# A change to a kernel

A Trainium2 kernel in raw Bass. Each change is traced through the code before it is run; then its result is given, and at the end why.

## The inputs

The reference program's inputs, by name, type and shape:

~~~text
x: float32 [128, 32, 128]
ctx_2048: float32 [128, 257, 256]
mask_BxS2_if0: int32 [128, 257]
L0_xattn_Wq: float32 [128, 1024]
L0_xattn_Wkv: float32 [256, 2048]
L0_xattn_null_kv: float32 [2, 64]
L0_xattn_Wout: float32 [1024, 128]
L0_xattn_ln_scale: float32 [128]
L0_xattn_ln_bias: float32 [128]
L0_attn_Wq: float32 [128, 128]
L0_attn_bq: float32 [128]
L0_attn_Wk: float32 [128, 128]
L0_attn_bk: float32 [128]
L0_attn_Wv: float32 [128, 128]
L0_attn_bv: float32 [128]
L0_attn_Wo: float32 [128, 128]
L0_attn_bo: float32 [128]
L0_attn_temperature: float32 []
L0_attn_landmark_idx: int32 [64]
L0_ffn_w_router: float32 [8, 128]
L0_ffn_w_up: float32 [8, 512, 128]
L0_ffn_b_up: float32 [8, 512]
L0_ffn_w_down: float32 [8, 128, 512]
L0_ffn_b_down: float32 [8, 128]
L1_xattn_W_in: float32 [128, 128]
L1_xattn_b_in: float32 [128]
L1_xattn_g_res: float32 [128]
L1_xattn_g_init: float32 [256]
L1_attn_in_proj_w: float32 [512, 128]
L1_attn_conv_weight: float32 [256, 4]
L1_attn_conv_bias: float32 [256]
L1_attn_A_log: float32 [16]
L1_attn_D: float32 [256]
L1_attn_delta_w: float32 [16, 256]
L1_attn_delta_b: float32 [16]
L1_attn_B_w: float32 [16, 256]
L1_attn_C_w: float32 [16, 256]
L1_attn_out_proj_w: float32 [128, 256]
L1_ffn_scale: float32 [128]
L1_ffn_gate_w: float32 [16, 128]
L1_ffn_gate_b: float32 [16]
L1_ffn_mlp1_w: float32 [16, 256, 128]
L1_ffn_mlp1_b: float32 [16, 256]
L1_ffn_mlp2_w: float32 [16, 128, 128]
L1_ffn_mlp2_b: float32 [16, 128]
L2_xattn_w_qkv: float32 [384, 128]
L2_xattn_w_proj: float32 [128, 128]
L2_xattn_b_proj: float32 [128]
L2_attn_ln1_w: float32 [128]
L2_attn_ln1_b: float32 [128]
L2_attn_ln2_w: float32 [128]
L2_attn_ln2_b: float32 [128]
L2_attn_Wr: float32 [128, 128]
L2_attn_Wk: float32 [128, 128]
L2_attn_Wv: float32 [128, 128]
L2_attn_Wo: float32 [128, 128]
L2_attn_decay: float32 [128]
L2_attn_u: float32 [128]
L2_attn_Wfk: float32 [512, 128]
L2_attn_Wfv: float32 [128, 512]
L2_attn_Wfr: float32 [128, 128]
L2_ffn_in_proj_w: float32 [384, 128]
L2_ffn_in_proj_b: float32 [384]
L2_ffn_out_w: float32 [128, 128]
L2_ffn_out_b: float32 [128]
L2_ffn_ln1_g: float32 [128]
L2_ffn_ln1_b: float32 [128]
L2_ffn_router_w: float32 [8, 128]
L2_ffn_router_b: float32 [8]
L2_ffn_w1: float32 [8, 128, 128]
L2_ffn_b1: float32 [8, 128]
L2_ffn_w2: float32 [8, 128, 128]
L2_ffn_b2: float32 [8, 128]
L2_ffn_ln2_g: float32 [128]
L2_ffn_ln2_b: float32 [128]
L3_xattn_W_in: float32 [128, 128]
L3_xattn_b_in: float32 [128]
L3_xattn_g_res: float32 [128]
L3_xattn_g_init: float32 [256]
L3_attn_W_qkv: float32 [384, 128]
L3_attn_W_out: float32 [128, 128]
L3_attn_b_out: float32 [128]
L3_attn_rel_emb: float32 [257, 16]
L3_ffn_W1: float32 [512, 128]
L3_ffn_b1: float32 [512]
L3_ffn_W2: float32 [128, 512]
L3_ffn_b2: float32 [128]
~~~

## The kernel

This version passes the check below. Parts that the changes do not touch are left out, as marked.

~~~python
from contextlib import ExitStack
import numpy as np
import concourse.bass as bass
from concourse import mybir
ALU = mybir.AluOpType
ACT = mybir.ActivationFunctionType
F32 = mybir.dt.float32
I32 = mybir.dt.int32
AX = mybir.AxisListType.X
ds = bass.ds
B, S, D = 128, 32, 128
TOK = B * S
P = 128
TILES = TOK // P
BT = P // S
CHUNK = 512
TC = CHUNK // P
CHUNKS = TOK // CHUNK
BC = CHUNK // S
KEYS = 257
C = 256
H16 = 16
DH = 8
# ... lines 24 to 28 left out
class Chain:
    def __init__(self, eng, sem, base=0, per=None):
        self.eng, self.sem, self.base, self.per, self.n = eng, sem, base, per, 0
    def __call__(self, ins):
        self.n += 1
        ins.then_inc(self.sem, 1)
        self.eng.wait_ge(self.sem, self.base + self.n)
    def done(self):
        assert self.per is None or self.n == self.per, f"chain {self.sem} has {self.n} links, not {self.per}"
# ... lines 38 to 41 left out
    def sem(self, name):
        self.sems.append(self.nc.alloc_semaphore(name=name))
        return self.sems[-1]
# ... lines 45 to 59 left out
    def sb(name, shape, dt=F32):
        return ctx.enter_context(nc.sbuf_tensor(name, list(shape), dt))
# ... lines 62 to 64 left out
def bcast(ap, axis, n):
    ap = ap.unsqueeze(axis)
    shape = list(ap.shape)
    shape[axis] = n
    return ap.broadcast_to(shape)
# ... lines 70 to 76 left out
        sb, ps = buffers(nc, ctx)
# ... lines 78 to 80 left out
        sums = sb(f"{name}_sums", [P, TILES])
# ... lines 82 to 89 left out
        rows = sb(f"{name}_rows", [P, 2, D])
        xn = sb(f"{name}_xn", [P, BANKS, TC, D])
        psT = ps(f"{name}_psT", [P, BANKS, CHUNK])
        loaded = k.sem(f"{name}_loaded")
        warmed = k.sem(f"{name}_warmed")
        stats_done = k.sem(f"{name}_stats_done")
        link = k.sem(f"{name}_link")
# ... lines 97 to 106 left out
        stored = [k.sem(f"{name}_stored{c}") for c in range(CHUNKS)]
# ... lines 108 to 114 left out
        rstd, scale = rs[:, 0], rs[:, 1 if twice else 0]
# ... lines 116 to 128 left out
            def _(sp):
                if by_rows:
                    sp.dma_start(rows[:, 0, :], k.a[gain].unsqueeze(0).broadcast_to([P, D])).then_inc(loaded, 16)
                    sp.dma_start(rows[:, 1, :], k.a[bias].unsqueeze(0).broadcast_to([P, D])).then_inc(loaded, 16)
                elif gain:
                    sp.dma_start(cols[:, 0:1], k.a[gain].unsqueeze(1)).then_inc(loaded, 16)
                    if bias:
                        sp.dma_start(cols[:, 1:2], k.a[bias].unsqueeze(1)).then_inc(loaded, 16)
                if fetch:
                    fetch(sp)
# ... lines 139 to 323 left out
                def _(pe):
                    for c in range(CHUNKS):
                        if whole:
                            pe.wait_ge(finished, c + 1)
                        else:
                            pe.wait_ge(applied[c], TC)
                        if c >= BANKS:
                            pe.wait_ge(stored[c - BANKS], 1)
                        for t in range(TC):
                            mm = pe.transpose(psT[:, c % BANKS, t * P:(t + 1) * P], rows_out(c)[:, t], k.ident[:])
                        mm.then_inc(turned, 1)
def route(v, ln, logits, tri, gt, eq, rank, mask, top, experts):
    other = bcast(logits, 2, experts)
    own = bcast(logits, 3, experts)
# ... lines 338 to 349 left out
    SLOTS = 8
# ... lines 351 to 355 left out
        sb, ps = buffers(nc, ctx)
# ... lines 357 to 379 left out
        loaded = k.sem(f"{name}_loaded")
# ... lines 381 to 410 left out
        link = k.sem(f"{name}_link")
# ... lines 412 to 567 left out
        sb, ps = buffers(nc, ctx)
        w = sb(f"{name}_w", [P, D])
        b_row = sb(f"{name}_b_row", [P, D])
        g_row = sb(f"{name}_g_row", [P, D])
        xs = sb(f"{name}_xs", [P, 2, CHUNK])
        patch = sb(f"{name}_patch", [P, 2, TC, D])
        loaded = k.sem(f"{name}_loaded")
# ... lines 575 to 592 left out
            def _(act):
                act.sem_inc(xs_ready, FREE)
                with act.Fori(0, CHUNKS // 2) as i:
                    for b in range(2):
                        c = i * 2 + b
                        act.wait_ge(projected, c + 1)
                        act.activation(xs[:, b, :], k.XT[:, ds(c * CHUNK, CHUNK)], ACT.Copy).then_inc(xs_ready, 1)
            @block.tensor
            def _(pe):
                pe.sem_inc(projected, FREE)
                pe.wait_ge(loaded, 48)
                with pe.Fori(0, CHUNKS // 2) as i:
                    for b in range(2):
                        c = i * 2 + b
                        pe.wait_ge(xs_ready, c + 1 + FREE)
                        pe.wait_ge(added, c + 1)
                        for t in range(TC):
                            mm = pe.matmul(psP[:, b, t * P:(t + 1) * P], xs[:, b, t * P:(t + 1) * P], w[:],
                                           start=True, stop=True)
                        mm.then_inc(projected, 1)
# ... lines 613 to 627 left out
            def _(v):
                v.sem_inc(added, FREE)
                with v.Fori(0, CHUNKS // 2) as i:
                    for b in range(2):
                        c = i * 2 + b
                        v.wait_ge(patch_ready, c + 1)
                        v.wait_ge(projected, c + 1 + FREE)
                        rows = patch[:, b].rearrange("p t d -> p (t d)")
                        v.tensor_tensor(rows, rows, psP[:, b], ALU.add).then_inc(summed, 1)
                        v.wait_ge(summed, c + 1)
                        at = k.X[:, ds(c * CHUNK, CHUNK)]
                        v.tensor_tensor(at, at, rows, ALU.add).then_inc(added, 1)
# ... lines 640 to 642 left out
    G = 4
    HALVES = CHUNKS // G
    with ctx:
        sb, ps = buffers(nc, ctx)
# ... lines 647 to 654 left out
        w_out = sb("m_w_out", [P, 2, D])
        ones = sb("m_ones", [P, P])
# ... lines 657 to 668 left out
        loaded = k.sem("m_loaded")
# ... lines 670 to 677 left out
        ones_set = k.sem("m_ones_set")
# ... lines 679 to 697 left out
        link = k.sem("m_link")
# ... lines 699 to 702 left out
            def _(g):
                g.memset(ones[:], 1.0).then_inc(ones_set, 1)
# ... lines 705 to 885 left out
        sb, ps = buffers(nc, ctx)
# ... lines 887 to 890 left out
        b_row = sb(f"{name}_b_row", [P, D])
# ... lines 892 to 899 left out
        loaded = k.sem(f"{name}_loaded")
# ... lines 901 to 914 left out
        sums_ready = k.sem(f"{name}_sums_ready")
        sums_spread = k.sem(f"{name}_sums_spread")
        weights_ready = k.sem(f"{name}_weights_ready")
        link = k.sem(f"{name}_link")
# ... lines 919 to 932 left out
            def _(g):
                if ternary:
                    g.memset(mean[:], 1.0 / (N * P * D)).then_inc(mean_set, 1)
                if gated:
                    with g.Fori(0, CHUNKS // 2) as i:
                        for b in range(2):
                            c = i * 2 + b
                            g.wait_ge(down_done, c + 1)
                            for n in range(N):
                                g.wait_ge(relu_done, c * N + n + 1)
                                g.tensor_tensor(hT[:, b, n], relu[:, n], relu[:, n],
                                                ALU.mult).then_inc(hidden_ready, 1)
# ... lines 945 to 1040 left out
        sb, ps = buffers(nc, ctx)
        w_rkv = sb("r_w_rkv", [P, 3, D])
        w_out = sb("r_w_out", [P, D])
# ... lines 1044 to 1069 left out
        loaded = k.sem("r_loaded")
# ... lines 1071 to 1181 left out
            def _(g):
                def add(j):
                    g.wait_ge(h_added, j + 1)
                    at = k.X[:, j * CHUNK:(j + 1) * CHUNK]
                    g.tensor_tensor(at, at, k.H[:, j * CHUNK:(j + 1) * CHUNK], ALU.add).then_inc(x_added, 1)
                g.memset(f1[:, :, :, 0:1], 0.0).then_inc(firsts_set, 1)
                g.memset(f2[:, :, :, 0:1], 1.0).then_inc(firsts_set, 1)
                g.memset(e2[:, :, :, 0:1], 1.0).then_inc(firsts_set, 1)
                g.memset(past[:, :, 0:1], 0.0).then_inc(firsts_set, 1)
                g.memset(low[:, :, :, 0:1], 1.0).then_inc(firsts_set, 1)
                for j in range(CHUNKS):
                    add(j)
# ... lines 1194 to 1298 left out
    G = 4
    V = DH + 1
    W = TC * G * S
    with ctx:
        sb, ps = buffers(nc, ctx)
        w_qk = sb("a_w_qk", [P, 2, D])
        w_v = sb("a_w_v", [P, D])
        w_out = sb("a_w_out", [P, D])
        b_row = sb("a_b_row", [P, D])
        bias = sb("a_bias", [P, G, G * S])
        own_head = sb("a_own_head", [P, G])
        own_batch = sb("a_own_batch", [P, G])
# ... lines 1311 to 1317 left out
        pt = sb("a_pt", [P, G, TC, G, S])
# ... lines 1319 to 1321 left out
        loaded = k.sem("a_loaded")
# ... lines 1323 to 1345 left out
        ones_set = k.sem("a_ones_set")
        context_done = k.sem("a_context_done")
# ... lines 1348 to 1517 left out
        sb, ps = buffers(nc, ctx)
        w = sb(f"{name}_w", [P, D])
        b_row = sb(f"{name}_b_row", [P, D])
        xs = sb(f"{name}_xs", [P, 2, CHUNK])
        rows = sb(f"{name}_rows", [P, 2, TC, D])
        psP = ps(f"{name}_psP", [P, 2, CHUNK])
        loaded = k.sem(f"{name}_loaded")
# ... lines 1525 to 1531 left out
            def _(sp):
                sp.dma_start(w[:], k.a[w_name]).then_inc(loaded, 16)
                sp.dma_start(b_row[:], k.a[b_name].partition_broadcast(P)).then_inc(loaded, 16)
            @block.scalar
            def _(act):
                with act.Fori(0, CHUNKS // 2) as i:
                    for b in range(2):
                        c = i * 2 + b
                        act.wait_ge(projected, c + 1)
                        act.activation(xs[:, b, :], k.XT[:, ds(c * CHUNK, CHUNK)], ACT.Copy).then_inc(xs_ready, 1)
            @block.tensor
            def _(pe):
                pe.sem_inc(projected, FREE)
                pe.wait_ge(loaded, 32)
                with pe.Fori(0, CHUNKS // 2) as i:
                    for b in range(2):
                        c = i * 2 + b
                        pe.wait_ge(xs_ready, c + 1)
                        pe.wait_ge(added, c + 1)
                        for t in range(TC):
                            mm = pe.matmul(psP[:, b, t * P:(t + 1) * P], xs[:, b, t * P:(t + 1) * P], w[:],
                                           start=True, stop=True)
                        mm.then_inc(projected, 1)
# ... lines 1555 to 1567 left out
def batch_attention(k):
    nc = k.nc
    ctx = Stage(k)
    G = 4
    VS = 4
    HALF = H16 // 2
    with ctx:
        sb, ps = buffers(nc, ctx)
# ... lines 1576 to 1589 left out
        pt = sb("b_pt", [P, H16, P])
        rec = sb("b_rec", [P, P])
        loaded = k.sem("b_loaded")
        def fetch(sp):
# ... lines 1594 to 1606 left out
        consts_set = k.sem("b_consts_set")
# ... lines 1608 to 1620 left out
        context_done = k.sem("b_context_done")
        inverted = k.sem("b_inverted")
        stored = k.sem("b_stored")
        with nc.Block() as block:
# ... lines 1625 to 1661 left out
            def _(pe):
# ... lines 1663 to 1683 left out
                def turn(s, slot, fresh):
# ... lines 1685 to 1725 left out
            def _(act):
# ... lines 1727 to 1737 left out
                def turn(s):
# ... lines 1739 to 1802 left out
def layer2_xattn(k):
    nc = k.nc
    ctx = Stage(k)
    G = 4
# ... lines 1807 to 1810 left out
    KT = 3
    SC = 4
    Q_AT, K_AT, OUT_AT = 9, 10, 3
    with ctx:
        sb, ps = buffers(nc, ctx)
# ... lines 1816 to 1818 left out
        b_row = sb("x_b_row", [P, D])
# ... lines 1820 to 1832 left out
        pt = sb("x_pt", [P, 2, KT, CHUNK])
        om = sb("x_om", [P, G, S])
        ot = sb("x_ot", [P, 2, P])
        loaded = k.sem("x_loaded")
        def fetch(sp):
# ... lines 1838 to 1865 left out
        context_done = k.sem("x_context_done")
# ... lines 1867 to 1873 left out
        with nc.Block() as block:
            @block.sync
            def _(sp):
                sp.wait_ge(cleared, 2)
                def load(m, slot, fresh):
# ... lines 1879 to 1899 left out
            def _(g):
# ... lines 1901 to 1911 left out
                def scale(n, slot):
# ... lines 1913 to 1937 left out
            def _(pe):
# ... lines 1939 to 1966 left out
                def turn(n, c, t):
# ... lines 1968 to 2112 left out
            def _(v):
# ... lines 2114 to 2129 left out
                def copy(n, c, first):
                    v.wait_ge(turned, n * KT + 1)
                    if not (first and c < 2):
                        v.wait_ge(context_done, n - 1)
                    v.tensor_copy(pt[:, c % 2, 0], psT[:, c * KT % 2]).then_inc(turn_read[0], 1)
                def pick(n, c, first):
                    q, j = c // G, c % G
                    v.wait_ge(context_done, n + 1)
# ... lines 2138 to 2143 left out
                    v.tensor_reduce(ot[:, q % 2, j * S:(j + 1) * S], om[:].rearrange("p q i -> p i q"),
                                    AX, ALU.add).then_inc(picked, 1)
                def invert(n, slot):
                    v.wait_ge(exp_done, (n + 1) * G)
                    v.reciprocal(rec[:, slot], sm[:, slot]).then_inc(inverted, 1)
# ... lines 2149 to 2178 left out
                copy(B - 1, BC - 1, False)
                pick(B - 2, BC - 2, False)
                pick(B - 1, BC - 1, False)
                add(CHUNKS, NG - 1)
def layer0_attn(k):
    nc = k.nc
    G = 4
# ... lines 2186 to 2191 stand in the diff
    q_dram = nc.dram_tensor("l_q_dram", (CHUNKS, P, G * CHUNK), F32).ap()
    k.dr_dram = nc.dram_tensor("dp_rows_dram", (P, TOK), F32).ap()
    ctx = Stage(k)
# ... lines 2195 to 2220 stand in the diff
    ctx = Stage(k)
    with ctx:
        sb, ps = buffers(nc, ctx)
# ... lines 2224 to 2229 left out
        own_batch = sb("l_own_batch", [P, G])
# ... lines 2231 to 2233 left out
        lk = sb("l_lk", [P, 4, CHUNK])
# ... lines 2235 to 2237 left out
        norm = sb("l_norm", [P, TC, 2, H16])
        dist = sb("l_dist", [P, 3, G, TC * G, S])
# ... lines 2240 to 2252 stand in the diff
        psR = ps("l_psR", [P, 2, CHUNK])
        consts_set = k.sem("l_consts_set")
        in_done = k.sem("l_in_done")
# ... lines 2256 to 2279 left out
        with nc.Block() as block:
            @block.sync
            def _(sp):
# ... lines 2283 to 2289 left out
                for i in range(CHUNKS):
# ... lines 2291 to 2308 left out
                    sp.dma_start(q_dram[i], turn[:].rearrange("p r w j -> p (r w j)")).then_inc(q_stored, 16)
# ... lines 2310 to 2378 left out
            def _(act):
# ... lines 2380 to 2385 left out
                def left(i, m):
                    if i:
                        act.wait_ge(scores_done, (i - 1) * 2 * G + (m + 1) * G)
                    for f in range(m * 2, m * 2 + 2):
                        act.wait_ge(in_done, i * 4 + f + 1)
                        for low in (0, 2 * S):
                            x = act.activation(lk[low:low + S, f], psA[low:low + S, f % 2], ACT.Identity,
                                               scale=-2.0, bias=b_kq2[low:low + S, f:f + 1])
# ... lines 2394 to 2403 left out
                def right_sides(i):
                    for t in range(TC):
                        if i:
                            act.wait_ge(r_stored[t], i * 16)
                        for half in range(2):
                            act.wait_ge(right_done[half], i * TC + t + 1)
                            act.activation(rb[:, t, :, half * 8:half * 8 + 8].rearrange("p b h d -> p h b d"),
                                           psR[0:S, half, 0:8 * G * V].rearrange("p (h b d) -> p h b d", h=8, b=G),
                                           ACT.Copy).then_inc(right_read[half], 1)
                act.wait_ge(loaded, 112)
                act.wait_ge(consts_set, 4)
# ... lines 2415 to 2431 left out
            def _(g):
# ... lines 2433 to 2449 left out
                g.wait_ge(consts_set, 4)
# ... lines 2451 to 2455 left out
            def _(v):
                v.wait_ge(loaded, 112)
                v.tensor_scalar(b_kq2[:], b_kq[:], -2.0, None, ALU.mult).then_inc(consts_set, 1)
                v.memset(lk[:], 1.0).then_inc(consts_set, 1)
                v.tensor_copy(vm[:, :, :, :, DH].rearrange("p t h b -> p (t h) b"),
                              bcast(own_batch[:], 1, TC * H16)).then_inc(consts_set, 1)
                v.reciprocal(temp[:], temp[:]).then_inc(temp_ready, 1)
                v.wait_ge(temp_ready, 1)
                v.tensor_scalar(ninv[:], temp[:], -1.0, None, ALU.mult).then_inc(consts_set, 1)
# ... lines 2465 to 2478 left out
                def norms(i):
                    v.wait_ge(squared, i + 1)
                    v.tensor_reduce(norm[:].rearrange("p t m h -> p t (m h)"),
                                    sq[:].rearrange("p t (h d) -> p t h d", d=DH), AX, ALU.add).then_inc(norm_ready, 1)
# ... lines 2483 to 2499 left out
                def turn_queries(i):
                    v.wait_ge(exp_q_done, i + 1)
                    if i:
# ... lines 2503 to 2508 stand in the diff
                for i in range(CHUNKS):
# ... lines 2510 to 2514 left out
                    turn_queries(i)
# ... lines 2516 to 2526 stand in the diff
        rr = sb("s_rr", [P, S, H16, V])
# ... lines 2528 to 2549 stand in the diff
        plug = sb("dp_plug", [P, S])
# ... lines 2551 to 2557 stand in the diff
        rms = sb("dp_rms", [P, TILES])
        picks = sb("dp_picks", [P, 2, CHUNK])
        mix = sb("dp_mix", [P, 2, CHUNK])
        rows = sb("dp_rows", [P, 2, CHUNK])
        hp = k.XT
# ... lines 2563 to 2571 stand in the diff
        plug_stored = k.sem("dp_plug_stored")
# ... lines 2573 to 2576 left out
        hp_ready = k.sem("dp_hp_ready")
# ... lines 2578 to 2584 left out
        plug_dram = nc.dram_tensor("dp_plug_dram", (B, S), F32).ap()
        loaded = k.sem("s_loaded")
        rr_loaded = k.sem("s_rr_loaded")
        link = k.sem("s_link")
        solved = k.sem("s_solved")
        stored = k.sem("s_stored")
# ... lines 2591 to 2616 stand in the diff
                sp.wait_ge(plug_stored, 16)
                spread(0)
                spread(1)
                for c in range(CHUNKS):
                    if c + 2 < CHUNKS:
                        sp.wait_ge(mixed, c + 1)
                        spread(c + 2)
# ... lines 2624 to 2632 stand in the diff
            @block.gpsimd
            def _(g):
                g.memset(ones[:], 1.0).then_inc(ones_set, 1)
                g.memset(expo[:], -0.5).then_inc(ones_set, 1)
                g.wait_ge(ones_set, 2)
                for c in range(CHUNKS):
                    tiles = slice(c * TC, (c + 1) * TC)
                    g.wait_ge(squared, (c + 1) * TC)
                    g.tensor_scalar(sumsq[:, tiles], sumsq[:, tiles], 1.0 / C / PATCH_GAIN ** 2, EPS / PATCH_GAIN ** 2,
                                    ALU.mult, ALU.add).then_inc(meansq_ready, 1)
                    g.wait_ge(meansq_ready, c + 1)
                    g.tensor_tensor(rms[:, tiles], sumsq[:, tiles], expo[:, tiles], ALU.pow).then_inc(rms_ready, 1)
# ... lines 2645 to 2662 stand in the diff
                        act.wait_ge(near_done, l - 3)
                    act.activation(away[:, l % 4], sums[:], ACT.Abs, scale=-1.0, bias=pos[:, l:l + 1])\
# ... lines 2665 to 2678 left out
                def copy_mix(c):
# ... lines 2680 to 2682 left out
                    act.activation(mix[:, c % 2], psG[:, c % 2], ACT.Copy).then_inc(mix_copied, 1)
                def copy_rows(c):
                    act.wait_ge(picked, c + 1)
                    if c >= 2:
# ... lines 2687 to 2694 stand in the diff
                    if l >= 2:
                        hits(l - 2)
                squares(0)
                for c in range(1, CHUNKS):
# ... lines 2699 to 2705 stand in the diff
                        onehot(c + 1)
                    copy_mix(c)
                    if c:
                        copy_rows(c - 1)
# ... lines 2710 to 2716 stand in the diff
                    if c >= 2:
                        pe.wait_ge(mix_copied, c - 1)
                    pe.matmul(psG[:, c % 2], decay[:], picks[:, c % 2], start=True, stop=True).then_inc(mixed, 1)
                def pick(c):
# ... lines 2721 to 2723 left out
                    for t in range(TC):
                        mm = pe.matmul(psD[:, c % 2, t * P:(t + 1) * P], mix[:, c % 2, t * P:(t + 1) * P],
                                       hp[:, (c * TC + t) * P:(c * TC + t + 1) * P], start=True, stop=True)
# ... lines 2727 to 2731 left out
                    pick(c)
# ... lines 2733 to 2760 stand in the diff
                    ln(v.tensor_scalar(piv[:], A[:, n, :, n], diag[:, n:n + 1], None, ALU.add))
                    ln(v.reciprocal(piv[:], piv[:]))
                    ln(v.tensor_tensor(rr[:, n], rr[:, n], bcast(piv[:], 2, V), ALU.mult))
                    if W == 0:
                        return
                    ln(v.tensor_copy(col[:, :, n + 1:S], A[:, n, :, n + 1:S]))
                    ln(v.tensor_tensor(A[:, n, :, n + 1:S], A[:, n, :, n + 1:S], bcast(piv[:], 2, W), ALU.mult))
# ... lines 2768 to 2785 left out
                def guarded(flag, steps):
# ... lines 2787 to 2789 left out
                    with v.Else():
                        v.sem_inc(link, ln.n - before)
                        v.wait_ge(link, ln.n)
                def run(step, tokens):
                    for n in tokens:
# ... lines 2795 to 2800 stand in the diff
                    v.tensor_scalar(plug[:], plug[:], slot[:, 0:1], None, ALU.add).then_inc(plug_ready, 1)
                for m in range(S // RUN):
                    guarded(any_i[0:1, m:m + 1], lambda: run(eliminate, range(m * RUN, (m + 1) * RUN)))
                    if m == 0:
                        plugs()
# ... lines 2806 to 2812 stand in the diff
    V = DH + 1
# ... lines 2814 to 2830 stand in the diff
        out_done = k.sem("y_out_done")
        added = k.sem("y_added")
        link = k.sem("y_link")
        with nc.Block() as block:
# ... lines 2835 to 2879 stand in the diff
                    pe.wait_ge(ot_ready, i + 1)
                    if i >= 2:
                        pe.wait_ge(added, i - 1)
                    for t in range(TC):
                        mm = pe.matmul(psP[:, i % 2, t * P:(t + 1) * P], ot[:, i % 2, t * P:(t + 1) * P], w_out[:],
# ... lines 2885 to 2887 left out
                for i in range(CHUNKS):
                    if i + 1 < CHUNKS:
                        contexts(i + 1)
# ... lines 2891 to 2897 stand in the diff
                    view = psO[:, i % 2, :, 0:TC // 2 * G * G * V].rearrange("p f (w d) -> p f w d", d=V)
                    ln(v.tensor_scalar(rec[:], view[:, :, :, DH], 1e-10, None, ALU.max))
                    ln(v.reciprocal(rec[:], rec[:]))
# ... lines 2901 to 2908 left out
                def add(i):
# ... lines 2910 to 2913 left out
                    v.tensor_tensor(at, at, rows[:].rearrange("p t d -> p (t d)"), ALU.add).then_inc(added, 1)
# ... lines 2915 to 2926 left out
        sb, ps = buffers(nc, ctx)
# ... lines 2928 to 2937 left out
def context_weights(k, w, w256_dram, nv_dram):
    nc = k.nc
    DK = 64
    ctx = Stage(k)
    with ctx:
        sb, ps = buffers(nc, ctx)
# ... lines 2944 to 2951 left out
        loaded = k.sem("d_loaded")
        def fetch(sp):
# ... lines 2954 to 2962 left out
        stored = k.sem("d_stored")
        LOADS = 7
        U_AT, N_AT, NV_AT, W_AT, END = 8, 16, 17, 21, 25
        with nc.Block() as block:
            @block.sync
            def _(sp):
                sp.wait_ge(taken, W_AT)
                for b in range(BT):
                    sp.dma_start(nv_dram[:, b].rearrange("q r d -> r q d").unsqueeze(0),
                                 nrow[:].rearrange("o (r q d) -> o r q d", r=4, d=D)).then_inc(stored, 16)
                sp.wait_ge(taken, END)
                sp.dma_start(w256_dram.rearrange("q b r d -> b r q d"),
                             w256[:].rearrange("b (r q d) -> b r q d", r=4, d=D)).then_inc(stored, 16)
                sp.wait_ge(stored, (BT + 1) * 16)
# ... lines 2977 to 3008 left out
            def _(act):
                for j in range(END):
                    bank = psW[:, j % 2]
                    act.wait_ge(filled, j + 1)
                    if j < U_AT:
                        x = act.activation(w["m"][:, 2 * j:2 * j + 2].rearrange("p h c -> p (h c)"), bank, ACT.Copy,
                                           scale=DK ** -0.5)
# ... lines 3016 to 3028 left out
def context_attention(k, w, w256_dram, nv_dram, att):
    nc = k.nc
    G = 4
# ... lines 3032 to 3040 left out
    with ctx:
        sb, ps = buffers(nc, ctx)
# ... lines 3043 to 3047 left out
        own = sb("c_own", [P, BT])
# ... lines 3049 to 3054 left out
        pt = sb("c_pt", [P, 2, 2, CHUNK])
# ... lines 3056 to 3083 left out
        context_done = k.sem("c_context_done")
# ... lines 3085 to 3090 left out
        with nc.Block() as block:
            @block.sync
            def _(sp):
                def load(p, slot, fresh):
# ... lines 3095 to 3179 left out
            def _(pe):
# ... lines 3181 to 3206 left out
                def turn(n, b):
# ... lines 3208 to 3335 left out
            def _(v):
                def read(bank, f, s, j):
# ... lines 3338 to 3354 left out
                def scale(n, b):
# ... lines 3356 to 3398 left out
        def sb(name, shape, dt=F32):
            return ctx.enter_context(nc.sbuf_tensor(name, list(shape), dt))
# ... lines 3401 to 3407 left out
            def _(sp):
                sp.dma_start(k.X[:].rearrange("p (t d) -> p t d", t=TILES),
                             args["x"].rearrange("(t p) d -> p t d", p=P)).then_inc(x_in, 16)
                sp.dma_start(k.ident[:], args["ident"]).then_inc(x_in, 16)
                sp.wait_ge(x_in, 32)
# ... lines 3413 to 3420 left out
            def _(sp):
                sp.dma_start(out.rearrange("(t p) d -> p t d", p=P),
                             k.X[:].rearrange("p (t d) -> p t d", t=TILES)).then_inc(x_out, 16)
                sp.wait_ge(x_out, 16)
# ... lines 3425 to 3428 left out
def gated_mixture(k):
# ... lines 3430 to 3433 left out
    SLOTS = 4
# ... lines 3435 to 3437 left out
    with ctx:
        sb, ps = buffers(nc, ctx)
# ... lines 3440 to 3462 left out
        loaded = k.sem("g_loaded")
        up_loaded = k.sem("g_up_loaded")
        down_loaded = k.sem("g_down_loaded")
        def fetch(sp):
# ... lines 3467 to 3494 left out
        link = k.sem("g_link")
# ... lines 3496 to 3513 left out
            def _(g):
                g.memset(zero[:], 0.0).then_inc(cleared, 1)
                for c in range(CHUNKS):
                    for e in range(E):
                        n = c * E + e
                        g.wait_ge(gate_done, n + 1)
                        if e % 4 == 0:
                            g.wait_ge(wide_loaded[c % 2][e // 4], (c // 2 + 1) * 16)
                        if n >= SLOTS:
                            g.wait_ge(down_done, n - SLOTS + 1)
                        g.tensor_tensor(hT[:, n % SLOTS], gate[:, n % SLOTS], wide[:, c % 2, e], ALU.mult)\
                            .then_inc(hidden_ready, 1)
# ... lines 3526 to 3779 left out
~~~

## The check

Each version is built for the chip and then run in the instruction-level simulator with its race detector on. The run must end, and the outputs must be finite and agree with the reference within bounds. A version can fail by a data race, a semaphore race, a deadlock, NaN or inf, wrong values, a read of memory that it has not written, or a refusal by the build. The simulator fills memory that was never written with NaN and refuses most reads of bytes that still belong to an earlier tile.

## Change 1, to the kernel above

~~~diff
--- before.py
+++ after.py
@@ -2186,6 +2186,7 @@
     V = DH + 1
     REG = 1e-6
     NL = 64
+    RUN = 4
     k_dram = nc.dram_tensor("l_k_dram", (TILES, P, G, G * S), F32).ap()
     r_dram = nc.dram_tensor("l_r_dram", (B, S, H16 * V), F32).ap()
     y_dram = nc.dram_tensor("l_y_dram", (B, S, H16 * V), F32).ap()
@@ -2195,26 +2196,30 @@
     with ctx:
         sb, _ = buffers(nc, ctx)
         A = sb("l_A", [P, S, H16, S])
-        kernel_matrices(k, q_dram, k_dram, A, r_dram)
+        marks = {"any": sb("s_any_i", [P, S // RUN], I32),
+                 "land": sb("s_land_i", [P, S], I32),
+                 "diag": sb("s_diag", [P, S]),
+                 "own": sb("s_own_land", [P, G]),
+                 "sums": sb("dp_sums", [P, KEYS])}
+        kernel_matrices(k, q_dram, k_dram, A, r_dram, marks, RUN, REG, NL)
         read = {"w_out": sb("y_w_out", [P, D]),
-                "own_batch": sb("y_own_batch", [P, G]),
+                "own": marks["own"],
                 "b_row": sb("y_b_row", [P, D]),
                 "pt": sb("y_pt", [P, 2, G, TC, G, S])}
         loaded = k.sem("y_loaded")
         pt_loaded = [k.sem(f"y_pt{n}_loaded") for n in range(2)]
         def fetch(sp):
             sp.dma_start(read["w_out"][:], k.a["L0_attn_WoT"]).then_inc(loaded, 16)
-            sp.dma_start(read["own_batch"][:], k.a["own_batch"]).then_inc(loaded, 16)
             sp.dma_start(read["b_row"][:], k.a["L0_attn_bo"].partition_broadcast(P)).then_inc(loaded, 16)
             for n in range(2):
                 sp.dma_start(read["pt"][:, n].rearrange("p r t q i -> p (r t q i)"), q_dram[n])\
                     .then_inc(pt_loaded[n], 16)
-        landmark_solve(k, A, r_dram, y_dram, k.dr_dram, REG, NL, fetch)
+        landmark_solve(k, A, r_dram, y_dram, k.dr_dram, marks, RUN, fetch)
         landmark_read(k, q_dram, y_dram, read, loaded, pt_loaded)
 def home(b):
     i, m = divmod(b, BC)
     return m // 8 * 64 + m % 8 * 4 + i // 4 * 32 + i % 4
-def kernel_matrices(k, q_dram, k_dram, A, r_dram):
+def kernel_matrices(k, q_dram, k_dram, A, r_dram, marks, RUN, REG, NL):
     nc = k.nc
     G = 4
     V = DH + 1
@@ -2240,13 +2245,33 @@
         turn = sb("l_turn", [P, G, TC * G, S])
         vm = sb("l_vm", [P, TC, H16, G, V])
         rb = sb("l_rb", [S, TC, G, H16, V])
+        idx_i = sb("s_idx_i", [P, NL], I32)
+        idx = sb("s_idx", [P, NL])
+        lens_i = sb("dp_lens_i", [P, KEYS], I32)
+        pos = sb("s_pos", [P, S])
+        own_pos = sb("s_own_pos", [P, 1])
+        cnt = sb("s_cnt", [P, S])
+        land = sb("s_land", [P, S])
+        any_f = sb("s_any_f", [P, S // RUN])
+        own_cnt = sb("s_own_cnt", [P, 1])
+        one = sb("s_one", [P, 1])
+        hit = turn[:].rearrange("p r w j -> p (r w j)").rearrange("p (i n) -> p i n", i=S)
+        lens = turn[:].rearrange("p r w j -> p (r w j)")[:, 0:KEYS]
+        wrap = turn[:].rearrange("p r w j -> p (r w j)")[:, 512:512 + NL]
         loaded = k.sem("l_loaded")
+        marks_loaded = k.sem("s_marks_loaded")
+        link = k.sem("s_marks_link")
         def fetch(sp):
             for to, name in ((w_kq, "L0_attn_w_kq"), (b_kq, "L0_attn_b_kq"), (w_tok, "L0_attn_w_tok"),
                              (own_head, "own_head"), (own_batch, "own_batch")):
                 sp.dma_start(to[:], k.a[name]).then_inc(loaded, 16)
             sp.dma_start(b_tok[:], k.a["L0_attn_b_tok"].partition_broadcast(P)).then_inc(loaded, 16)
             sp.dma_start(temp[:], k.a["L0_attn_temperature"].partition_broadcast(P)).then_inc(loaded, 16)
+            sp.dma_start(idx_i[:], k.a["L0_attn_landmark_idx"].partition_broadcast(P)).then_inc(marks_loaded, 16)
+            sp.dma_start(pos[:], k.a["pos"].partition_broadcast(P)).then_inc(marks_loaded, 16)
+            sp.dma_start(lens_i[:], k.a["mask_BxS2_if0"]).then_inc(marks_loaded, 16)
+            for q in range(BT):
+                sp.dma_start(own_pos[q * S:(q + 1) * S], k.a["pos"].unsqueeze(1)).then_inc(marks_loaded, 16)
         normalise(k, "n0a", k.X, fetch=fetch)
         psA = ps("l_psA", [P, 2, CHUNK])
         psS = ps("l_psS", [P, G, CHUNK])
@@ -2503,6 +2528,35 @@
                         v.wait_ge(q_stored, i * 16)
                     v.transpose(turn[:].rearrange("p r w j -> p (r w j)"),
                                 dist[:, 2].rearrange("p r w j -> p (r w j)")).then_inc(turned, 1)
+                def landmarks():
+                    ln = Chain(v, link)
+                    v.wait_ge(marks_loaded, 16 * 7)
+                    v.wait_ge(consts_set, 4)
+                    ones = one[:].broadcast_to([P, KEYS])
+                    ln(v.memset(one[:], 1.0))
+                    sums = marks["sums"]
+                    ln(v.tensor_copy(lens, lens_i[:]))
+                    ln(v.tensor_tensor_scan(sums[:], ones, lens, 0.0, ALU.mult, ALU.add))
+                    ln(v.tensor_scalar(sums[:], sums[:], 1.0, None, ALU.subtract))
+                    ln(v.tensor_scalar(lens, sums[:], 0.0, float(S), ALU.is_lt, ALU.mult))
+                    ln(v.tensor_tensor(sums[:], sums[:], lens, ALU.add))
+                    ln(v.tensor_copy(idx[:], idx_i[:]))
+                    ln(v.tensor_scalar(wrap, idx[:], 0.0, float(S), ALU.is_lt, ALU.mult))
+                    ln(v.tensor_tensor(idx[:], idx[:], wrap, ALU.add))
+                    ln(v.tensor_scalar(idx[:], idx[:], 0.0, float(S - 1), ALU.max, ALU.min))
+                    ln(v.tensor_scalar(wrap, idx[:], own_pos[:, 0:1], None, ALU.is_equal))
+                    ln(v.tensor_reduce(own_cnt[:], wrap, AX, ALU.max))
+                    ln(v.tensor_scalar(marks["own"][:], own_batch[:], own_cnt[:, 0:1], None, ALU.mult))
+                    ln(v.tensor_tensor(hit, bcast(idx[:], 1, S), bcast(pos[:], 2, NL), ALU.is_equal))
+                    ln(v.tensor_reduce(cnt[:], hit, AX, ALU.add))
+                    ln(v.tensor_scalar(land[:], cnt[:], 1.0, None, ALU.min))
+                    ln(v.tensor_scalar(cnt[:], cnt[:], 1.0, None, ALU.max))
+                    ln(v.reciprocal(marks["diag"][:], cnt[:]))
+                    ln(v.tensor_scalar(marks["diag"][:], marks["diag"][:], REG, None, ALU.mult))
+                    ln(v.tensor_copy(marks["land"][:], land[:]))
+                    ln(v.tensor_reduce(any_f[:], land[:].rearrange("p (m n) -> p m n", n=RUN), AX, ALU.max))
+                    ln(v.tensor_copy(marks["any"][:], any_f[:]))
+                landmarks()
                 right_operand(0)
                 tokens(0)
                 norms(0)
@@ -2516,11 +2570,11 @@
                     if more:
                         tokens(i + 1)
                         norms(i + 1)
-def landmark_solve(k, A, r_dram, y_dram, dr_dram, REG, NL, fetch):
+def landmark_solve(k, A, r_dram, y_dram, dr_dram, marks, RUN, fetch):
     nc = k.nc
     V = DH + 1
-    RUN = 4
     PART = 8
+    SLOTS = 4
     ctx = Stage(k)
     with ctx:
         sb, ps = buffers(nc, ctx)
@@ -2528,22 +2582,10 @@
         tmp = sb("s_tmp", [P, PART, H16, S])
         tmp_r = sb("s_tmp_r", [P, PART * 2, H16, V])
         col = sb("s_col", [P, H16, S])
-        idx_i = sb("s_idx_i", [P, NL], I32)
-        idx = sb("s_idx", [P, NL])
-        wrap = sb("s_wrap", [P, NL])
-        pos = sb("s_pos", [P, S])
-        hit = sb("s_hit", [P, S, NL])
-        cnt = sb("s_cnt", [P, S])
-        land = sb("s_land", [P, S])
-        land_i = sb("s_land_i", [P, S], I32)
-        any_f = sb("s_any_f", [P, S // RUN])
-        any_i = sb("s_any_i", [P, S // RUN], I32)
-        diag = sb("s_diag", [P, S])
+        pos = sb("s_pos2", [P, S])
+        land_i, any_i, diag, sums = marks["land"], marks["any"], marks["diag"], marks["sums"]
         piv = sb("s_piv", [P, H16])
-        lens_i = sb("dp_lens_i", [P, KEYS], I32)
-        lens = sb("dp_lens", [P, KEYS])
-        ones = sb("dp_ones", [P, KEYS])
-        sums = sb("dp_sums", [P, KEYS])
+        ones = sb("dp_ones", [P, S])
         away = sb("dp_away", [P, 4, KEYS])
         near = sb("dp_near", [P, 2, KEYS])
         bound = sb("dp_bound", [P, S])
@@ -2551,7 +2593,7 @@
         slot = sb("dp_slot", [P, 1])
         part = sb("dp_part", [P, 1])
         decay = sb("dp_decay", [P, P])
-        patch = sb("dp_patch", [P, 2, TC, C])
+        patch = sb("dp_patch", [P, SLOTS, TC, C])
         square = sb("dp_square", [P, 2, C])
         sumsq = sb("dp_sumsq", [P, TILES])
         expo = sb("dp_expo", [P, TILES])
@@ -2563,9 +2605,8 @@
         psG = ps("dp_psG", [P, 2, CHUNK])
         psD = ps("dp_psD", [P, 2, CHUNK])
         dp_loaded = k.sem("dp_loaded")
-        patch_loaded = [k.sem(f"dp_patch{n}_loaded") for n in range(2)]
+        patch_loaded = [k.sem(f"dp_patch{n}_loaded") for n in range(SLOTS)]
         ones_set = k.sem("dp_ones_set")
-        sums_ready = k.sem("dp_sums_ready")
         away_ready = k.sem("dp_away_ready")
         near_done = k.sem("dp_near_done")
         plug_ready = k.sem("dp_plug_ready")
@@ -2591,26 +2632,24 @@
         with nc.Block() as block:
             @block.sync
             def _(sp):
-                sp.dma_start(idx_i[:], k.a["L0_attn_landmark_idx"].partition_broadcast(P)).then_inc(loaded, 16)
+                sp.dma_start(rr[:].rearrange("p i h d -> p i (h d)"), r_dram).then_inc(rr_loaded, 16)
                 sp.dma_start(pos[:], k.a["pos"].partition_broadcast(P)).then_inc(loaded, 16)
-                sp.dma_start(rr[:].rearrange("p i h d -> p i (h d)"), r_dram).then_inc(rr_loaded, 16)
-                sp.dma_start(lens_i[:], k.a["mask_BxS2_if0"]).then_inc(dp_loaded, 16)
                 sp.dma_start(slot[:], k.a["slot"]).then_inc(dp_loaded, 16)
                 sp.dma_start(part[:], k.a["part"]).then_inc(dp_loaded, 16)
                 sp.dma_start(decay[:], k.a["decay"]).then_inc(dp_loaded, 16)
                 def patches(c):
                     for q in range(BT):
-                        sp.dma_start(patch[q * S:(q + 1) * S, c % 2],
+                        sp.dma_start(patch[q * S:(q + 1) * S, c % SLOTS],
                                      k.a["ctx"][c * BC + q:(c + 1) * BC:BT, 0:S, :].rearrange("t p c -> p t c"))\
-                            .then_inc(patch_loaded[c % 2], 16)
+                            .then_inc(patch_loaded[c % SLOTS], 16)
                 def spread(c):
                     sp.dma_start(picks[:, c % 2], plug_dram.rearrange("b l -> (b l)")[c * CHUNK:(c + 1) * CHUNK]
                                  .partition_broadcast(P)).then_inc(plug_spread[c % 2], 16)
-                patches(0)
-                patches(1)
+                for c in range(SLOTS):
+                    patches(c)
                 fetch(sp)
-                for c in range(2, CHUNKS):
-                    sp.wait_ge(hp_ready, (c - 1) * TC)
+                for c in range(SLOTS, CHUNKS):
+                    sp.wait_ge(hp_ready, (c - SLOTS + 1) * TC)
                     patches(c)
                 sp.wait_ge(plug_ready, 1)
                 sp.dma_start(plug_dram, plug[:]).then_inc(plug_stored, 16)
@@ -2624,9 +2663,12 @@
                     sp.wait_ge(rows_ready, c + 1)
                     sp.dma_start(dr_dram[:, c * CHUNK:(c + 1) * CHUNK], rows[:, c % 2]).then_inc(rows_stored[c % 2], 16)
                 sp.wait_ge(solved, 1)
-                for b in range(0, B, 8):
-                    at = home(b)
-                    sp.dma_start(y_dram[b:b + 8], rr[at:at + 29:4].rearrange("p i h d -> p i (h d)")).then_inc(stored, 16)
+                for r in range(4):
+                    for half in range(2):
+                        for b in (half * 64 + r * 16, half * 64 + r * 16 + 8):
+                            at = home(b)
+                            sp.dma_start(y_dram[b:b + 8], rr[at:at + 29:4].rearrange("p i h d -> p i (h d)"))\
+                                .then_inc(stored, 16)
                 sp.wait_ge(stored, 16 * (B // 8))
                 for n in range(2):
                     sp.wait_ge(rows_stored[n], 16 * (CHUNKS // 2))
@@ -2645,18 +2687,18 @@
             @block.scalar
             def _(act):
                 def squares(c):
-                    act.wait_ge(patch_loaded[c % 2], (c // 2 + 1) * 16 * BT)
+                    act.wait_ge(patch_loaded[c % SLOTS], (c // SLOTS + 1) * 16 * BT)
                     for t in range(TC):
                         n = c * TC + t
                         if n >= 2:
                             act.wait_ge(squared, n - 1)
-                        act.activation(square[:, n % 2], patch[:, c % 2, t], ACT.Square,
+                        act.activation(square[:, n % 2], patch[:, c % SLOTS, t], ACT.Square,
                                        accum_out=sumsq[:, n:n + 1]).then_inc(squared, 1)
                 def rows_of_patches(c):
                     act.wait_ge(rms_ready, c + 1)
                     for t in range(TC):
                         n = c * TC + t
-                        act.activation(hp[:, n * D:(n + 1) * D], patch[:, c % 2, t, 0:D], ACT.Copy,
+                        act.activation(hp[:, n * D:(n + 1) * D], patch[:, c % SLOTS, t, 0:D], ACT.Copy,
                                        scale=rms[:, n:n + 1]).then_inc(hp_ready, 1)
                 def distance(l):
                     if l >= 4:
@@ -2687,8 +2729,7 @@
                         act.wait_ge(rows_stored[c % 2], c // 2 * 16)
                     act.activation(rows[:, c % 2], psD[:, c % 2], ACT.Copy).then_inc(rows_ready, 1)
                 act.wait_ge(ones_set, 2)
-                act.wait_ge(sums_ready, 1)
-                act.wait_ge(loaded, 32)
+                act.wait_ge(loaded, 16)
                 for l in range(S + 2):
                     if l < S:
                         distance(l)
@@ -2699,7 +2740,7 @@
                     squares(c)
                     rows_of_patches(c - 1)
                 rows_of_patches(CHUNKS - 1)
-                act.wait_ge(dp_loaded, 16 * 4)
+                act.wait_ge(dp_loaded, 16 * 3)
                 onehot(0)
                 for c in range(CHUNKS):
                     if c + 1 < CHUNKS:
@@ -2710,7 +2751,7 @@
                 copy_rows(CHUNKS - 1)
             @block.tensor
             def _(pe):
-                pe.wait_ge(dp_loaded, 16 * 4)
+                pe.wait_ge(dp_loaded, 16 * 3)
                 pe.wait_ge(hp_ready, TILES)
                 def mixture_of(c):
                     pe.wait_ge(onehot_ready, c + 1)
@@ -2733,28 +2774,6 @@
             @block.vector
             def _(v):
                 ln = Chain(v, link)
-                v.wait_ge(dp_loaded, 16 * 4)
-                v.wait_ge(ones_set, 2)
-                ln(v.tensor_copy(lens[:], lens_i[:]))
-                ln(v.tensor_tensor_scan(sums[:], ones[:], lens[:], 0.0, ALU.mult, ALU.add))
-                ln(v.tensor_scalar(sums[:], sums[:], 1.0, None, ALU.subtract))
-                ln(v.tensor_scalar(lens[:], sums[:], 0.0, float(S), ALU.is_lt, ALU.mult))
-                ln(v.tensor_tensor(sums[:], sums[:], lens[:], ALU.add))
-                v.sem_inc(sums_ready, 1)
-                v.wait_ge(loaded, 32)
-                ln(v.tensor_copy(idx[:], idx_i[:]))
-                ln(v.tensor_scalar(wrap[:], idx[:], 0.0, float(S), ALU.is_lt, ALU.mult))
-                ln(v.tensor_tensor(idx[:], idx[:], wrap[:], ALU.add))
-                ln(v.tensor_scalar(idx[:], idx[:], 0.0, float(S - 1), ALU.max, ALU.min))
-                ln(v.tensor_tensor(hit[:], bcast(idx[:], 1, S), bcast(pos[:], 2, NL), ALU.is_equal))
-                ln(v.tensor_reduce(cnt[:], hit[:], AX, ALU.add))
-                ln(v.tensor_scalar(land[:], cnt[:], 1.0, None, ALU.min))
-                ln(v.tensor_scalar(cnt[:], cnt[:], 1.0, None, ALU.max))
-                ln(v.reciprocal(diag[:], cnt[:]))
-                ln(v.tensor_scalar(diag[:], diag[:], REG, None, ALU.mult))
-                ln(v.tensor_copy(land_i[:], land[:]))
-                ln(v.tensor_reduce(any_f[:], land[:].rearrange("p (m n) -> p m n", n=RUN), AX, ALU.max))
-                ln(v.tensor_copy(any_i[:], any_f[:]))
                 v.wait_ge(rr_loaded, 16)
                 def eliminate(n):
                     W = S - n - 1
@@ -2795,6 +2814,8 @@
                         guarded(land_i[0:1, n:n + 1], lambda: step(n))
                 def plugs():
                     v.wait_ge(near_done, S)
+                    v.wait_ge(ones_set, 2)
+                    v.wait_ge(dp_loaded, 16 * 3)
                     ln(v.tensor_scalar(bound[:], bound[:], 1.0, None, ALU.min))
                     ln(v.tensor_tensor_scan(plug[:], ones[:, 0:S], bound[:], 0.0, ALU.mult, ALU.add))
                     ln(v.tensor_scalar(plug[:], plug[:], 1.0, 0.0, ALU.subtract, ALU.max))
@@ -2806,7 +2827,7 @@
                 for m in range(S // RUN - 1, -1, -1):
                     guarded(any_i[0:1, m:m + 1],
                             lambda: run(substitute, range((m + 1) * RUN - 1, max(m * RUN, 1) - 1, -1)))
-                v.tensor_tensor(rr[:], rr[:], bcast(bcast(land[:], 2, H16), 3, V), ALU.mult).then_inc(solved, 1)
+                v.sem_inc(solved, 1)
 def landmark_read(k, q_dram, y_dram, read, loaded, pt_loaded):
     nc = k.nc
     G = 4
@@ -2814,17 +2835,17 @@
     ctx = Stage(k)
     with ctx:
         sb, ps = buffers(nc, ctx)
-        w_out, own_batch, b_row, pt = read["w_out"], read["own_batch"], read["b_row"], read["pt"]
-        yy = sb("y_yy", [P, TC, H16, V])
-        ym = sb("y_ym", [P, TC, H16, G, V])
+        w_out, own, b_row, pt = read["w_out"], read["own"], read["b_row"], read["pt"]
+        yy = sb("y_yy", [P, 2, TC, H16, V])
+        ym = sb("y_ym", [P, 2, TC, H16, G, V])
         rec = sb("y_rec", [P, 2, TC // 2 * G * G])
         ob = sb("y_ob", [P, 2, TC // 2 * G * G, DH])
         ot = sb("y_ot", [P, 2, CHUNK])
         rows = sb("y_rows", [P, TC, D])
         psO = ps("y_psO", [P, 2, 2, CHUNK])
         psP = ps("y_psP", [P, 2, CHUNK])
-        y_loaded = [k.sem(f"y_y{t}_loaded") for t in range(TC)]
-        ym_ready = k.sem("y_ym_ready")
+        y_loaded = [[k.sem(f"y_y{n}{t}_loaded") for t in range(TC)] for n in range(2)]
+        ym_ready = [k.sem(f"y_ym{t}_ready") for t in range(TC)]
         context_done = k.sem("y_context_done")
         context_ready = k.sem("y_context_ready")
         ot_ready = k.sem("y_ot_ready")
@@ -2835,45 +2856,54 @@
             @block.sync
             def _(sp):
                 def load(i, t):
-                    sp.dma_start(yy[:, t:t + 1].rearrange("p t h d -> p t (h d)"),
+                    sp.dma_start(yy[:, i % 2, t:t + 1].rearrange("p t h d -> p t (h d)"),
                                  y_dram.rearrange("b j c -> (b j) c").rearrange("(t p) c -> p t c", p=P)
-                                 [:, ds(i * TC + t, 1)]).then_inc(y_loaded[t], 16)
+                                 [:, ds(i * TC + t, 1)]).then_inc(y_loaded[i % 2][t], 16)
                 def load_queries(i):
                     sp.wait_ge(context_done, (i - 1) * TC)
                     sp.dma_start(pt[:, i % 2].rearrange("p r t q i -> p (r t q i)"), q_dram[i])\
                         .then_inc(pt_loaded[i % 2], 16)
-                for t in range(TC):
-                    load(0, t)
-                for i in range(1, CHUNKS):
+                for i in range(2):
                     for t in range(TC):
-                        sp.wait_ge(ym_ready, (i - 1) * TC + t + 1)
                         load(i, t)
-                    if i >= 2:
-                        load_queries(i)
+                for i in range(2, CHUNKS):
+                    for t in range(TC):
+                        sp.wait_ge(ym_ready[t], (i - 2) * (1 if t % 2 == 0 else G) + (1 if t % 2 == 0 else G))
+                        load(i, t)
+                    load_queries(i)
             @block.gpsimd
             def _(g):
-                g.wait_ge(loaded, 48)
                 for i in range(CHUNKS):
-                    for t in range(TC):
-                        g.wait_ge(y_loaded[t], (i + 1) * 16)
-                        if i:
-                            g.wait_ge(context_done, (i - 1) * TC + t + 1)
-                        g.tensor_tensor(ym[:, t], bcast(yy[:, t], 2, G), bcast(bcast(own_batch[:], 1, H16), 3, V),
-                                        ALU.mult).then_inc(ym_ready, 1)
+                    for t in range(0, TC, 2):
+                        g.wait_ge(y_loaded[i % 2][t], (i // 2 + 1) * 16)
+                        if i >= 2:
+                            g.wait_ge(context_done, (i - 2) * TC + t + 1)
+                        g.tensor_tensor(ym[:, i % 2, t], bcast(yy[:, i % 2, t], 2, G), bcast(bcast(own[:], 1, H16), 3, V),
+                                        ALU.mult).then_inc(ym_ready[t], 1)
+            @block.scalar
+            def _(act):
+                for i in range(CHUNKS):
+                    for t in range(1, TC, 2):
+                        act.wait_ge(y_loaded[i % 2][t], (i // 2 + 1) * 16)
+                        if i >= 2:
+                            act.wait_ge(context_done, (i - 2) * TC + t + 1)
+                        for b in range(G):
+                            act.activation(ym[:, i % 2, t, :, b, :], yy[:, i % 2, t], ACT.Copy,
+                                           scale=own[:, b:b + 1]).then_inc(ym_ready[t], 1)
             @block.tensor
             def _(pe):
-                pe.wait_ge(loaded, 48)
+                pe.wait_ge(loaded, 32)
                 def contexts(i):
                     pe.wait_ge(pt_loaded[i % 2], (i // 2 + 1) * 16)
                     if i >= 2:
                         pe.wait_ge(context_ready, i - 1)
                     for t in range(TC):
-                        pe.wait_ge(ym_ready, i * TC + t + 1)
+                        pe.wait_ge(ym_ready[t], (i + 1) * (1 if t % 2 == 0 else G))
                         at = t % 2 * G * G * V
                         rows = psO[:, i % 2, t // 2, at:at + G * G * V].rearrange("p (b q d) -> p q b d", b=G, q=G)
                         for q in range(G):
                             for r in range(G):
-                                mm = pe.matmul(rows[r * S:(r + 1) * S, q], pt[:, i % 2, r, t, q, :], ym[:, t, r * G + q],
+                                mm = pe.matmul(rows[r * S:(r + 1) * S, q], pt[:, i % 2, r, t, q, :], ym[:, i % 2, t, r * G + q],
                                                start=True, stop=True)
                         mm.then_inc(context_done, 1)
                 def output(i):
@@ -2891,7 +2921,7 @@
                     output(i)
             @block.vector
             def _(v):
-                v.wait_ge(loaded, 48)
+                v.wait_ge(loaded, 32)
                 ln = Chain(v, link)
                 def divide(i):
                     v.wait_ge(context_done, (i + 1) * TC)
~~~

### Trace

1. Hunks in order.
 - `layer0_attn`: `RUN = 4` and a `marks` dict (any, land, diag, own, sums) in the outer stage. `own_batch` leaves `read`, and `fetch` loses one DMA.
 - `kernel_matrices`: small tiles; `hit`, `lens`, `wrap` as views of `turn`; `marks_loaded`, `link`; seven more fetch DMAs; `landmarks()` before `right_operand(0)`.
 - `landmark_solve`: mark computation removed, `ones` cut to `[P, S]`, `patch` from 2 to 4 slots, `dp_loaded` 64→48, `loaded` 32→16, `y_dram` stores reordered, final `land` multiply replaced by `v.sem_inc(solved, 1)`.
 - `landmark_read`: `yy` and `ym` doubled, `y_loaded` per slot and t, `ym_ready` per t, odd t moved to ScalarE, `loaded` 48→32.

2. Fetch counts. `marks_loaded` gets idx_i, pos, lens_i and BT = 128/32 = 4 pieces of `own_pos`: 7 DMAs, 112. The wait is `16 * 7`, the full total, so no partial count is trusted, as the Trainium skill's DMA page requires. The four pieces cover partitions 0-31, 32-63, 64-95, 96-127. `loaded` keeps 5 + 2 = 7 DMAs, matching 112.

3. Do the views of `turn` fit? `turn` is 4·16·32 = 2048 elements per partition. `hit` is 32·64 = 2048, `lens` is 0..256, `wrap` is 512..575. `hit` covers `wrap`, but the last reader of `wrap`, `ln(v.tensor_reduce(own_cnt[:], wrap, ...))`, comes earlier, and `Chain` waits for each completion. `hit` is read by the chained `cnt` reduction. `turn_queries(0)` writes `turn` later on the same engine, after every chain wait, and the store into `q_dram[i]` reads it after that transpose. No printed line gives another engine a write of `turn`; lines 2310 to 2378 are not visible.

4. Write before read inside `landmarks()`. `one` is memset before the scan; its broadcast is `[P, 257]` with step 0, matching `lens`. `own_batch` is covered by the earlier `loaded, 112` wait. `consts_set` receives exactly four increments in the printed vector code (b_kq2, lk, vm, ninv), so the wait of 4 is reachable. All `tensor_tensor` inputs start at partition 0, so the VectorE different-quadrant hazard does not arise. `own_pos` and `own_cnt` are `[P, 1]` scalars of fp32.

5. Does `own` mean what `own_batch` times `land` meant? In the read, `(t p)` over `(b j)` puts j at p % 32, and `own_pos[p]` = pos[p % 32]. `own_cnt` is the max of the equality, 0 or 1, over the same clamped `idx`. Every row's nine columns are thereby zeroed for a non-landmark j, including the denominator column. Formerly `rr * land` did this before the store. A non-landmark row now reaches `y_dram` unmasked; it was also computed before and then multiplied by 0, so a non-finite value there would already have spoiled the passing version. The values agree.

6. Removed solve waits. ScalarE loses `sums_ready`; `sums` is now written in the preceding stage, each writer chained before that vector program ends, and the matrices `A` cross the same stage boundary. The boundary's own code is left out. VectorE loses waits on `dp_loaded` and `ones_set` at the top; `plugs()` regains both before `ones[:, 0:S]` and `slot[:, 0:1]` are read. `dp_loaded` now has slot, part, decay: 48, full. `loaded` has pos alone: 16, before `pos[:, l:l+1]`.

7. Is `v.sem_inc(solved, 1)` early? A sequencer increment does not itself prove engine completion. Each step seen uses `ln(...)`, which stops the vector sequencer until the increment has arrived, and the Else branch adds the missing links and waits `ln.n`. The tail of `substitute` lies in lines 2768 to 2785. In what is printed, all `rr` writes are complete before the increment.

8. Patch ring. `patches(0..3)` fill slots 0..3 freely. c = 4 waits `hp_ready` ≥ 4, c = 5 waits 8, c = 7 waits 16. `hp_ready` 4 means rows_of_patches(0) has finished slot 0; its `rms_ready` wait followed `squared` ≥ 4, so the square reads are done too. ScalarE runs squares(0), squares(1), rows(0), so squares(4) does not block the release of slot 0. Waits: c = 0 expects 64, c = 4 expects 128, c = 7 on slot 3 expects 128. The second set of increments follows the first wait, so neither deadlock nor mixed increments result.

9. Store order. b = half·64 + r·16 + {0, 8} gives 0, 8, 64, 72, 16, 24, 80, 88, ..., 112, 120: all 16 multiples of 8 once. `home` still names the first partition of each, and `stored` reaches 256.

10. Read stage, loads. Chunks 0 and 1 go to slots 0 and 1. load(2, 0) waits `ym_ready[0]` ≥ 1; load(2, 1) waits `ym_ready[1]` ≥ 4, ScalarE's four copies for chunk 0. load(7, t) waits 6 or 24: chunk 5 finished. `y_loaded[0][t]` reaches 16, 32, 48, 64 for chunks 0, 2, 4, 6, each issued after the previous consumer. `load_queries(2)` waits `context_done` ≥ 4, so slot 0 of `pt` is free.

11. Read stage, `ym`. Chunk 2, t = 1 waits `context_done` ≥ 2, which is chunk 0's t = 1 matmul; TensorE matmuls complete in program order, per the Trainium skill's TensorE page. Chunk 7, t = 3 waits 24, chunk 5's last. TensorE waits `ym_ready[t]` ≥ i+1 or 4(i+1): 1/4 at first, 8/32 at the end. Could sp starve a producer? sp at chunk i needs contexts only through i-2, and those needed chunks loaded earlier. No cycle.

12. Operand shapes. ScalarE writes `ym[:, i % 2, t, :, b, :]`, `[128, 16, 9]`, from `yy[:, i % 2, t]`, the same shape, with a `[P, 1]` scale; Copy with such a scale already serves `hp`. GpSimd touches SBUF only. The `loaded` total is now w_out and b_row, 32, and GpSimd reads neither.

13. Space. Solve loses `hit` (8192 B), about 5.3 KB of small tiles and part of `ones`, gains 8192 B in `patch` plus about 1.3 KB of `marks`: a net drop. `kernel_matrices` grows by about 3.3 KB in all; its total includes unseen tiles and cannot be formed. Read grows by 2304 + 9216 B after the solve tiles are released.

14. Weighing. The riskiest new access is the `turn` reuse by `landmarks()`, closed by the chain wait after each instruction and by `turn_queries` coming later on VectorE. The next is the bare `solved` increment, closed by `self.eng.wait_ge`. What remains open is unseen, among others: space in `kernel_matrices`, semaphore count, and any leftover use of a removed name in unprinted lines. No printed line fails, so a pass is forecast.

Verdict before the run: it passes the check (chance of passing: 85 in 100).

### Result

The version passed the check. It also gave the right result on a Trainium2 chip.

## Why change 1 passed

A near version failed with a data race:

~~~text
RaceCondition: Single-core race (core 0)
READ(l_lk) without proper synchronization with prior op WRITE(l_lk) which is Activation instruction #1170, but this READ is only synchronized with Activation instructions through #1167.
Prior Instruction I-6051 : ACT Activation wait:S[l_in_done]>=1 out=[dt.float32@l_lk_set:[[2048, 32], [1, 512]]] in=[dt.float32@l_psA_set:[[1024, 32], [1, 512]], dt.float32@l_b_kq2_set:[[4, 32], [1, 1]], -2, 0] func=ActivationFunctionType.Identity 
[cut]
~~~

From that version to this one:

~~~diff
--- before.py
+++ after.py
@@ -2255,4 +2255,5 @@
         any_f = sb("s_any_f", [P, S // RUN])
         own_cnt = sb("s_own_cnt", [P, 1])
+        one = sb("s_one", [P, 1])
         hit = turn[:].rearrange("p r w j -> p (r w j)").rearrange("p (i n) -> p i n", i=S)
         lens = turn[:].rearrange("p r w j -> p (r w j)")[:, 0:KEYS]
@@ -2532,5 +2533,6 @@
                     v.wait_ge(marks_loaded, 16 * 7)
                     v.wait_ge(consts_set, 4)
-                    ones = lk[:, 0, 0:KEYS]
+                    ones = one[:].broadcast_to([P, KEYS])
+                    ln(v.memset(one[:], 1.0))
                     sums = marks["sums"]
                     ln(v.tensor_copy(lens, lens_i[:]))
~~~

The place most easily broken is the multiplicand of the scan in `landmarks()`. It must stay 1.0 until `v.tensor_tensor_scan(sums[:], ones, lens, ...)` has read it. In this version `one = sb("s_one", [P, 1])` belongs to VectorE alone in the printed lines: `ln(v.memset(one[:], 1.0))` fills it, the chain waits for that write, and the scan reads it broadcast with step 0.

The near version took `ones = lk[:, 0, 0:KEYS]`, which holds 1.0 after `v.memset(lk[:], 1.0)`. But in the printed lines ScalarE at first waits only for `consts_set` 4, `loaded` and `in_done`; then `left` writes `lk[low:low + S, f]`, first with f = 0, once `in_done` is 1. The message names that write: I-6051, wait `l_in_done]>=1`, 32 partitions by 512 elements.

Nothing printed makes VectorE's later read of `lk` ordered against it: `landmarks()` waits on `marks_loaded`, `consts_set` and VectorE's own chain alone. The reader is cut from the message; the scan is the only use of `ones` there, and its read of `lk` is the only one that the diff removes, so the scan is the reader. The rule, that a cross-engine access needs a semaphore, is in the Trainium skill's picture of independent engines, and the checker enforced it here. On a chip the scan could have multiplied by ScalarE's values; that is not run.

The trace in hindsight. Step 4 has the access that decided it: `one` is a tile of its own, memset and chained before the scan. The trace did not connect this to `lk` and ranked the reuse of `turn` as riskiest.

Step 7 says "Each step seen uses `ln(...)`"; the last printed write of `plug` uses `.then_inc(plug_ready, 1)` instead. It does not touch `rr`.

Step 13 says "about 5.3 KB of small tiles and part of `ones`". The small tiles sum to 4428 B; the 900 B cut from `ones` brings it to 5328 B, so the 5.3 KB is right only when read as both together.

The stage boundary in step 6, the tail of `substitute` in step 7 and the space in step 13 rested on left-out lines; the pass settles these for the check, and the right result on the chip supports them.

To carry over. When constants are taken from a tile that another engine later overwrites, check that a wait keeps that overwrite after the read. A sharing of the start semaphore, as with `consts_set`, does not order the two.
